# A change to a kernel

A Trainium2 kernel in Tile for eight cores. Each change is traced through the code before it is run; then its result is given, and at the end why.

## The inputs

From the reference program:

~~~python
kernel_name = 'mk_early_fusion_d1_tok_img1024_r4_dc9029'
~~~

The reference program's inputs, by name, type and shape, before any split over the cores:

~~~text
x: bfloat16 [32, 3, 96, 96]
txt: bfloat16 [32, 77, 256]
L0_tok_Wp: bfloat16 [768, 256]
L0_tok_bp: bfloat16 [256]
L0_tok_ln1_g: bfloat16 [768]
L0_tok_ln1_b: bfloat16 [768]
L0_tok_ln2_g: bfloat16 [256]
L0_tok_ln2_b: bfloat16 [256]
L0_attn_Wq: bfloat16 [256, 256]
L0_attn_Wk: bfloat16 [256, 256]
L0_attn_Wv: bfloat16 [256, 256]
L0_attn_Wproj: bfloat16 [256, 256]
L0_attn_lq1: bfloat16 [16]
L0_attn_lk1: bfloat16 [16]
L0_attn_lq2: bfloat16 [16]
L0_attn_lk2: bfloat16 [16]
L0_ffn_w_gate: bfloat16 [704, 256]
L0_ffn_w_up: bfloat16 [704, 256]
L0_ffn_w_down: bfloat16 [256, 704]
~~~

## The kernel

This version passes the check below. Lines that stand in the diff are not repeated here, as marked.

~~~python
import math
from contextlib import ExitStack
import ml_dtypes
import numpy as np
import concourse.tile as tile
from concourse import mybir
F32 = mybir.dt.float32
BF = mybir.dt.bfloat16
F16 = mybir.dt.float16
U16 = mybir.dt.uint16
A = mybir.AluOpType
AF = mybir.ActivationFunctionType
AX = mybir.AxisListType
NB = 4
NI = 36
NX = 77
T = NI + NX
D = 256
FF = 704
EPS = 1e-5
LI = 0.8 - 0.6 * math.exp(-0.3 * 4)
RMS_EPS = float(np.finfo(np.float32).eps)
GROUPS = [list(range(8))]
NEG = -30000.0
RND = float(1.5 * 2**23 * 512)
def input_shard_spec():
    ax = ("core_a", "core_b", "hbm")
    return {
        "x": (ax, None, None, None),
        "txt": (ax, None, None),
        "L0_ffn_w_gate": (ax, None),
        "L0_ffn_w_up": (ax, None),
        "L0_ffn_w_down": (ax, None),
    }
def _consts():
    P = 128
    ident = np.eye(P, dtype=np.float32)
    perm = np.zeros((P, P), np.float32)
    for j in range(P):
        perm[(j // 16) * 16 + (j % 16 + 8) % 16, j] = 1.0
    center = ident.copy()
    for h in range(4):
        center[32 * h : 32 * h + 32, 32 * h : 32 * h + 32] -= 1.0 / 32
    k = np.arange(P)
    maskn = np.where(k[None, :] > k[:, None], NEG, 0.0)[:, :T]
    maskt = np.where(k[:, None] > k[None, :], NEG, 0.0)[:, :T]
    inv = (1.0 / 10000.0 ** (np.arange(0, 16, 2, dtype=np.float32) / 16)).astype(np.float32)
    t = np.arange(T, dtype=np.float32)
    fr = np.outer(t, inv)
    ct = np.zeros((P, T), np.float32)
    st = np.zeros((P, T), np.float32)
# ... lines 52 to 58 stand in the diff
    exp_ = np.zeros((P, 4 * P), np.float32)
# ... lines 60 to 139 stand in the diff
        KK = [cp.tile([128, 2, 2, 128], BF, name=f"KK{p}") for p in range(2)]
        PT = [cp.tile([128, 16, 128], BF, name=f"PT{p}") for p in range(2)]
        for t_ in QM:
            G.memset(t_[:].rearrange("p a b c t -> p (a b c) t")[:, :, T:128], 0.0)
        for t_ in KK:
            G.memset(t_[:].rearrange("p a b t -> p (a b) t")[:, :, T:128], 0.0)
        for t_ in PT:
            G.memset(t_[:, :, T:128], 0.0)
        VA = cp.tile([128, NB, 8, 33], BF, name="VA")
# ... lines 149 to 164 stand in the diff
        V.tensor_reduce(ls[:, 0:2], lp[:], AX.X, A.add)
# ... lines 166 to 266 stand in the diff
            s14 = pool.tile([128, nb], F32, name="s14" + sfx)
            V.tensor_scalar(s14[:P_], am[:P_], 16384.0 / 6.0, 1e-12 * 16384.0, A.mult, A.max)
# ... lines 269 to 461 stand in the diff
~~~

## The check

Each version is built for the chip and then run in the instruction-level simulator with its race detector on. The run must end, and the outputs must be finite and agree with the reference within bounds. A version can fail by a data race, a semaphore race, a deadlock, NaN or inf, wrong values, a read of memory that it has not written, or a refusal by the build. The simulator fills memory that was never written with NaN and refuses most reads of bytes that still belong to an earlier tile. Tile gives a tile its slot at its first write; tiles of one tag take their slots in the order in which the code first writes them, while other ready work may be reordered; a deadlock over slots is found when the kernel is built.

## Change 1, to the kernel above

~~~diff
--- before.py
+++ after.py
@@ -52,7 +52,7 @@
     for p in range(P):
         d = p % 16
         ct[p] = np.cos(fr[:, d % 8])
-        st[p] = np.sin(fr[:, d % 8]) * (1.0 if d < 8 else -1.0)
+        st[p] = np.sin(fr[:, d % 8]) * (-1.0 if d < 8 else 1.0)
     blk = np.zeros((P, 32), np.float32)
     for p in range(P):
         blk[p, (p // 16) * 4 : (p // 16) * 4 + 4] = 1.0
@@ -60,80 +60,90 @@
     for i in range(4):
         for hh in range(8):
             exp_[32 * i + 4 * hh, 128 * i + 16 * hh : 128 * i + 16 * hh + 16] = 1.0
-    bf = np.concatenate([ident, perm, center, maskn, maskt, ct, st, blk, exp_], 1)
+    parts = [("center", center), ("perm", perm), ("blk", blk), ("ct", ct), ("st", st), ("exp", exp_), ("maskn", maskn), ("maskt", maskt)]
+    bf = np.concatenate([a for _, a in parts], 1)
     offs = {}
     o = 0
-    for n, a in [("ident", ident), ("perm", perm), ("center", center), ("maskn", maskn), ("maskt", maskt), ("ct", ct), ("st", st), ("blk", blk), ("exp", exp_)]:
+    for n, a in parts:
         offs[n] = (o, a.shape[1])
         o += a.shape[1]
-    f = np.zeros((P, 16), np.float32)
-    f[:, 0] = ((k // 16) % 2 == 0).astype(np.float32)
-    f[:, 1] = ((k // 16) % 2 == 1).astype(np.float32)
-    for h in range(6):
-        f[16 * h : 16 * h + 16, 2 + h] = 1.0
-    f[:, 8] = EPS
-    f[:, 9] = RMS_EPS
-    f[:, 10] = 0.0
-    return bf.astype(ml_dtypes.bfloat16), offs, f
+    f = np.zeros((P, 8), np.float32)
+    f[:, 0] = (k // 16) % 2 == 0
+    f[:, 1] = (k // 16) % 2 == 1
+    f[:, 2] = EPS
+    f[:, 3] = RMS_EPS
+    return ident.astype(ml_dtypes.bfloat16), bf.astype(ml_dtypes.bfloat16), offs, f
 def kernel(tc: tile.TileContext, ins: dict, outs: list) -> None:
     nc = tc.nc
     V, G, S, PE, SP = nc.vector, nc.gpsimd, nc.scalar, nc.tensor, nc.sync
     out = outs[0]
-    bfc, offs, fc = _consts()
+    idc, bfc, offs, fc = _consts()
+    c_id = nc.inline_tensor(idc, name="c_id")
     c_bf = nc.inline_tensor(bfc, name="c_bf")
     c_f = nc.inline_tensor(fc, name="c_f")
     with ExitStack() as st:
         cp = st.enter_context(tc.sbuf_pool(name="cp", bufs=1))
-        wp = st.enter_context(tc.sbuf_pool(name="wp", bufs=2))
+        wp = st.enter_context(tc.sbuf_pool(name="wp", bufs=3))
         ps = st.enter_context(tc.psum_pool(name="ps", bufs=2))
-        def bank(tag):
-            return ps.tile([128, 512], F32, name="pt_" + tag, tag=tag)
-        def bankb(tag):
-            return ps.tile([128, 1024], BF, name="pb_" + tag, tag=tag)
+        def bank2():
+            return ps.tile([128, 2, 512], F32, name="pa", tag="a", bufs=3)
+        def bank():
+            return ps.tile([128, 512], F32, name="pf", tag="b", bufs=2)
+        def bankb():
+            return ps.tile([128, 1024], BF, name="pb", tag="b", bufs=2)
         S.preload_act_table_set("natural_log_exp_and_others")
-        xn = cp.tile([96, 3, NB, 96], BF, name="xn")
-        for c, e in zip(range(3), (SP, S, SP)):
-            e.dma_start(out=xn[:, c], in_=ins["x"][:, c].rearrange("b y w -> y b w"))
-        cb = cp.tile([128, bfc.shape[1]], BF, name="cb")
-        S.dma_start(out=cb[:], in_=c_bf[:, :])
-        cf = cp.tile([128, 16], F32, name="cf")
-        SP.dma_start(out=cf[:], in_=c_f[:, :])
-        wpt = cp.tile([48, 16, D], BF, name="wpt")
-        for c in range(3):
-            SP.dma_start(out=wpt[16 * c : 16 * c + 16], in_=ins["L0_tok_Wp"].rearrange("(a q c) e -> c q a e", q=16, c=3)[c])
-        gb = cp.tile([48, 2, 16], BF, name="gb")
-        for c in range(3):
-            G.dma_start(out=gb[16 * c : 16 * c + 16, 0], in_=ins["L0_tok_ln1_g"].rearrange("(a q c) -> c q a", q=16, c=3)[c])
-        for c in range(3):
-            G.dma_start(out=gb[16 * c : 16 * c + 16, 1], in_=ins["L0_tok_ln1_b"].rearrange("(a q c) -> c q a", q=16, c=3)[c])
+        ident = cp.tile([128, 128], BF, name="ident")
+        S.dma_start(out=ident[:], in_=c_id[:, :])
+        xn = cp.tile([96, NB, 3, 96], BF, name="xn")
+        for i in range(2):
+            SP.dma_start(out=xn[:, 2 * i : 2 * i + 2].rearrange("y b c w -> y (b c) w"), in_=ins["x"][2 * i : 2 * i + 2].rearrange("b c y w -> y (b c) w"))
+        gb = cp.tile([128, 2, 16], BF, name="gb")
+        V.memset(gb[:], 0.0)
+        wpt = cp.tile([128, 16, D], BF, name="wpt")
+        for o in (0, 64):
+            S.dma_start(out=gb[o : o + 48, 0], in_=ins["L0_tok_ln1_g"].rearrange("(a r) -> r a", r=48))
+            SP.dma_start(out=wpt[o : o + 48], in_=ins["L0_tok_Wp"].rearrange("(a r) e -> r a e", r=48))
+        cf = cp.tile([128, 8], F32, name="cf")
+        S.dma_start(out=cf[:], in_=c_f[:, :])
+        G.dma_start(out=gb[0:48, 1], in_=ins["L0_tok_ln1_b"].rearrange("(a r) -> r a", r=48))
         bp = cp.tile([128, 2], BF, name="bp")
         G.dma_start(out=bp[:], in_=ins["L0_tok_bp"].rearrange("(h p) -> p h", p=128))
+        wn = cp.tile([128, 4, 2, D], BF, name="wn")
+        wnames = ["L0_attn_Wq", "L0_attn_Wk", "L0_attn_Wv", "L0_attn_Wproj"]
+        for i in range(2):
+            S.dma_start(out=wn[:, i], in_=ins[wnames[i]].rearrange("(o p) i -> p o i", p=128))
         H = cp.tile([128, NB, D], BF, name="H")
-        S.dma_start(out=H[NI:T], in_=ins["txt"].rearrange("b t d -> t b d"))
+        SP.dma_start(out=H[NI:T], in_=ins["txt"].rearrange("b t d -> t b d"))
+        cb = cp.tile([128, bfc.shape[1]], BF, name="cb")
+        SP.dma_start(out=cb[:], in_=c_bf[:, :])
         g2 = cp.tile([128, 2, D], BF, name="g2")
         S.dma_start(out=g2[:, 0], in_=ins["L0_tok_ln2_g"][:].partition_broadcast(128))
         S.dma_start(out=g2[:, 1], in_=ins["L0_tok_ln2_b"][:].partition_broadcast(128))
+        for i in range(2, 4):
+            SP.dma_start(out=wn[:, i], in_=ins[wnames[i]].rearrange("(o p) i -> p o i", p=128))
         wf = cp.tile([128, 768], BF, name="wf")
         G.memset(wf[:], 0.0)
         SP.dma_start(out=wf[0:88, 0:256], in_=ins["L0_ffn_w_gate"][:, :])
         SP.dma_start(out=wf[0:88, 256:512], in_=ins["L0_ffn_w_up"][:, :])
         SP.dma_start(out=wf[96:128, 0:704], in_=ins["L0_ffn_w_down"][:, :])
-        wn = cp.tile([128, 4, 2, D], BF, name="wn")
-        for i, n in enumerate(["L0_attn_Wq", "L0_attn_Wk", "L0_attn_Wv", "L0_attn_Wproj"]):
-            (S, SP)[i % 2].dma_start(out=wn[:, i], in_=ins[n].rearrange("(o p) i -> p o i", p=128))
         lt = cp.tile([128, 4, 16], BF, name="lt")
         for i, n in enumerate(["L0_attn_lq1", "L0_attn_lk1", "L0_attn_lq2", "L0_attn_lk2"]):
             G.dma_start(out=lt[:, i], in_=ins[n][:].partition_broadcast(128))
         def cst(n):
             o, w = offs[n]
             return cb[:, o : o + w]
-        ident, perm, center, maskn, maskt, ct, stt_, blk, expm = [cst(n) for n in ("ident", "perm", "center", "maskn", "maskt", "ct", "st", "blk", "exp")]
-        m0, m1, hind = cf[:, 0:1], cf[:, 1:2], cf[:, 2:8]
-        eps_c, rms_c = cf[:, 8:9], cf[:, 9:10]
-        ones_f = cp.tile([96, 128], F32, name="ones_f")
-        G.memset(ones_f[:], 1.0 / 768)
-        ones_b = cp.tile([48, 1], BF, name="ones_b")
-        G.memset(ones_b[:], 1.0)
+        center, perm, blk, ctab, stab, expm, maskn, maskt = [cst(n) for n in ("center", "perm", "blk", "ct", "st", "exp", "maskn", "maskt")]
+        m01 = [cf[:, 0:1], cf[:, 1:2]]
+        eps_c, rms_c = cf[:, 2:3], cf[:, 3:4]
+        xp = cp.tile([96, 24, 64], BF, name="xp")
+        V.memset(xp[:, :, 48:64], 0.0)
+        warm = cp.tile([128, 512], BF, name="warm")
+        V.memset(warm[:], 0.0)
+        ones = cp.tile([128, 128], BF, name="ones")
+        V.memset(ones[:], 1.0)
+        pw_ = bank()
+        for _ in range(9):
+            PE.matmul(pw_[:], warm[:, 0:128], warm[:], start=True, stop=True)
         XT = cp.tile([128, 2, NB, 128], BF, name="XT")
         G.memset(XT[:].rearrange("p a b t -> p (a b) t")[:, :, T:128], 0.0)
         QM = [cp.tile([128, 2, 2, 2, 128], BF, name=f"QM{p}") for p in range(2)]
@@ -149,16 +159,177 @@
         G.memset(VA[:].rearrange("p b h d -> p (b h) d")[:, :, 32:33], 1.0)
         OT = [cp.tile([128, 2, 128], BF, name=f"OT{p}") for p in range(2)]
         HQT = [cp.tile([128, 6, 128], BF, name=f"HQT{p}") for p in range(2)]
-        for t_ in OT + HQT:
+        XQ = [cp.tile([128, 2, 128], BF, name=f"XQ{b}") for b in range(NB)]
+        for t_ in OT + HQT + XQ:
             G.memset(t_[:, :, T:128], 0.0)
+        HQ = [cp.tile([128, 768], BF, name=f"HQ{p}") for p in range(2)]
+        for t_ in HQ:
+            G.memset(t_[:, 704:768], 0.0)
         yT = cp.tile([128, 2, 176], BF, name="yT")
         G.memset(yT[:, :, 144:176], 0.0)
+        sd = cp.tile([128, 176], BF, name="sd")
+        G.memset(sd[:, 144:176], 1.0)
         def rsqrt(out_, in_, eps_ap=None, scale=1.0, tmp=None):
             if eps_ap is None:
                 S.activation(tmp, in_, AF.Ln, scale=scale)
             else:
                 S.activation(tmp, in_, AF.Ln, bias=eps_ap, scale=scale)
             return S.activation(out_, tmp, AF.Exp, scale=-0.5)
+        TXg = cp.tile([128, 12, 96], BF, name="TXg")
+        TXr = cp.tile([128, 12, 96], BF, name="TXr")
+        TXq = cp.tile([128, 12, 96], BF, name="TXq")
+        for i in range(2):
+            for b in (2 * i, 2 * i + 1):
+                o_ = xp[:, 6 * b : 6 * b + 6, 0:48].rearrange("y w (q c) -> y w q c", c=3)
+                i_ = xn[:, b].rearrange("y c (w q) -> y w q c", q=16)
+                (V.tensor_copy if b % 2 == 0 else S.copy)(o_, i_)
+            pb = bankb()
+            for k in range(6):
+                t_ = 12 * i + 2 * k
+                PE.transpose(pb[:, k * 96 : k * 96 + 96], xp[:, t_ : t_ + 2].rearrange("y t r -> y (t r)"), ident[0:96, 0:96])
+            pv_ = pb[:, 0:576].rearrange("p (n a) -> p n a", a=16)
+            dv = lambda x_: x_[:, 6 * i : 6 * i + 6].rearrange("p t (h a) -> p (t h) a", a=16)
+            V.tensor_tensor(dv(TXg), pv_, gb[:, 0:1].to_broadcast([128, 36, 16]), A.mult)
+            S.activation(dv(TXq), pv_, AF.Square)
+            S.copy(dv(TXr), pv_)
+        pcs = bank()
+        for h in range(2):
+            for a in range(16):
+                PE.matmul(pcs[:, 2 * h : 2 * h + 2], wpt[0:48, a, h * 128 : h * 128 + 128], gb[0:48, :, a], start=(a == 0), stop=(a == 15))
+        pcv = pcs[:, 0:4].rearrange("p (h s) -> p s h", s=2)
+        ncs = cp.tile([128, 2], F32, name="ncs")
+        V.tensor_scalar(ncs[:], pcv[:, 0], -1.0 / 768, None, A.mult)
+        bpf = cp.tile([128, 2], F32, name="bpf")
+        V.tensor_tensor(bpf[:], pcv[:, 1], bp[:], A.add)
+        def tokv(x_, w, a):
+            return x_[64 * w : 64 * w + 48].rearrange("p (b w) (h a) -> p a b h w", b=NB, a=16)[:, a]
+        pst = bank2()
+        for s, x_ in enumerate((TXr, TXq)):
+            for a in range(16):
+                for w in range(2):
+                    PE.matmul(pst[:, w, s * 72 : s * 72 + 72], ones[64 * w : 64 * w + 48], tokv(x_, w, a), start=(a == 0), stop=(a == 15), tile_position=(64 * w, 0))
+        py = bank2()
+        for h in range(2):
+            for a in range(16):
+                for w in range(2):
+                    PE.matmul(py[:, w, h * 72 : h * 72 + 72], wpt[64 * w : 64 * w + 48, a, h * 128 : h * 128 + 128], tokv(TXg, w, a), start=(a == 0), stop=(a == 15), tile_position=(64 * w, 0))
+        musq = wp.tile([128, 2, 72], F32, name="musq", bufs=1)
+        S.activation(musq[:], pst[:, :, 0:72], AF.Square, scale=1.0 / 768)
+        varb = wp.tile([128, 2, 72], F32, name="varb", bufs=1)
+        V.scalar_tensor_tensor(varb[:], pst[:, :, 72:144], 1.0 / 768, musq[:], A.mult, A.subtract)
+        lnt = wp.tile([128, 2, 72], F32, name="lnt", bufs=1)
+        S.activation(lnt[:], varb[:], AF.Ln, bias=eps_c)
+        sdv = sd[:, 0:144].rearrange("p (n w) -> p w n", w=2)
+        S.activation(sdv, lnt[:], AF.Exp, scale=0.5)
+        mus = wp.tile([128, 2, 72], F32, name="mus", bufs=1)
+        S.copy(mus[:], pst[:, :, 0:72])
+        ya = wp.tile([128, 2, 2, 72], F32, name="ya", bufs=1)
+        for h in range(2):
+            V.scalar_tensor_tensor(ya[:, h], mus[:], ncs[:, h : h + 1], py[:, :, h * 72 : h * 72 + 72], A.mult, A.add)
+        for h in range(2):
+            V.scalar_tensor_tensor(yT[:, h, 0:144].rearrange("p (n w) -> p w n", w=2), sdv, bpf[:, h : h + 1], ya[:, h], A.mult, A.add)
+        psd = bank()
+        pyt = bankb()
+        for b in range(NB):
+            o = 64 * (b % 2)
+            PE.matmul(psd[o : o + 64, b // 2 : b // 2 + 1], sd[:, b * 36 : b * 36 + 64], ident[:, 0:1], start=True, stop=True)
+        for b in range(NB):
+            o = 64 * (b % 2)
+            for h in range(2):
+                c0 = (b // 2) * 256 + h * 128
+                PE.transpose(pyt[o : o + 64, c0 : c0 + 128], yT[:, h, b * 36 : b * 36 + 64], ident[:])
+        sdc = wp.tile([128, 2], F32, name="sdc", bufs=1)
+        V.tensor_copy(sdc[:], psd[:, 0:2])
+        e2 = wp.tile([128, 2], F32, name="e2", bufs=1)
+        V.scalar_tensor_tensor(e2[:], sdc[:], EPS, sdc[:], A.mult, A.mult)
+        bst = wp.tile([128, 2, 6], F32, name="bst", bufs=1)
+        bmv = wp.tile([128, 2, 2], F32, name="bmv", bufs=1)
+        brs = wp.tile([128, 3, 2], F32, name="brs", bufs=1)
+        for p in range(2):
+            V.bn_stats(bst[:, p], pyt[:, p * 256 : p * 256 + 256])
+            V.bn_aggr(bmv[:, p], bst[:, p])
+        V.tensor_tensor(brs[:, 2], bmv[:, :, 1], e2[:], A.add)
+        rsqrt(brs[:, 0], brs[:, 2], None, 1.0, brs[:, 1])
+        z = wp.tile([128, 2, D], BF, name="z", bufs=1)
+        zg = wp.tile([128, 2, D], BF, name="zg", bufs=1)
+        for p in range(2):
+            V.tensor_scalar(z[:, p], pyt[:, p * 256 : p * 256 + 256], bmv[:, p, 0:1], brs[:, 0, p : p + 1], A.subtract, A.mult)
+            V.tensor_tensor(zg[:, p], z[:, p], g2[:, 0], A.mult)
+            for b in (2 * p, 2 * p + 1):
+                o = 64 * (b % 2)
+                V.tensor_tensor(H[0:NI, b], zg[o : o + NI, p], g2[o : o + NI, 1], A.add)
+        WQK = cp.tile([128, 2, 2, D], BF, name="WQK")
+        WVP = cp.tile([128, 2, 2, D], BF, name="WVP")
+        for w in range(4):
+            pb = bank()
+            for ib in range(2):
+                for ob in range(2):
+                    PE.matmul(pb[:, ib * 256 + ob * 128 : ib * 256 + ob * 128 + 128], wn[:, w, ob, ib * 128 : ib * 128 + 128], center if w == 2 else ident[:], start=True, stop=True)
+            dst = WQK[:, w] if w < 2 else WVP[:, w - 2]
+            S.copy(dst.rearrange("p a b -> p (a b)"), pb[:])
+        ct8 = cp.tile([128, 8, T], BF, name="ct8")
+        st8 = cp.tile([128, 8, T], BF, name="st8")
+        G.tensor_copy(ct8[:], ctab.unsqueeze(1).to_broadcast([128, 8, T]))
+        G.tensor_copy(st8[:], stab.unsqueeze(1).to_broadcast([128, 8, T]))
+        def front(p):
+            s6 = wp.tile([128, 2, 6], F32, name="s6h")
+            mv = wp.tile([128, 2, 2], F32, name="mvh")
+            r2 = wp.tile([128, 2, 2], F32, name="r2h")
+            for i in range(2):
+                V.bn_stats(s6[:T, i], H[:T, 2 * p + i])
+                V.bn_aggr(mv[:T, i], s6[:T, i])
+            rsqrt(r2[:T, 0], mv[:T, :, 1], eps_c[:T], 1.0, r2[:T, 1])
+            hn = wp.tile([128, 2, D], BF, name="hn")
+            pb = bankb()
+            pbv = pb[:, 0:512].rearrange("p (a b t) -> p a b t", a=2, b=2)
+            for i in range(2):
+                V.tensor_scalar(hn[:T, i], H[:T, 2 * p + i], mv[:T, i, 0:1], r2[:T, 0, i : i + 1], A.subtract, A.mult)
+                for kk in range(2):
+                    PE.transpose(pbv[:, kk, i, 0:T], hn[:T, i, kk * 128 : kk * 128 + 128], ident[:T, :T])
+            S.copy(XT[:, :, 2 * p : 2 * p + 2, 0:T], pbv[:, :, :, 0:T])
+        def vproj(p):
+            pv = bank()
+            for i in range(2):
+                for kk in range(2):
+                    PE.matmul(pv[:, i * 256 : i * 256 + 256], XT[:, kk, 2 * p + i, :], WVP[:, 0, kk], start=(kk == 0), stop=(kk == 1))
+            S.copy(VA[:T, 2 * p : 2 * p + 2, :, 0:32], pv[:T].rearrange("p (b h d) -> p b h d", b=2, h=8))
+        def qk(p):
+            pr = bank2()
+            for w in range(2):
+                for g in range(2):
+                    for kk in range(2):
+                        PE.matmul(pr[:, w, g * 226 : g * 226 + 226], WQK[:, w, kk, g * 128 : g * 128 + 128], XT[:, kk, 2 * p : 2 * p + 2, 0:T], start=(kk == 0), stop=(kk == 1))
+            sqq = wp.tile([128, 2, 452], BF, name="sqq", bufs=2)
+            S.activation(sqq[:], pr[:, :, 0:452], AF.Square)
+            pss = bank()
+            for i in range(4):
+                PE.matmul(pss[32 * i : 32 * i + 32, 0:226], blk, sqq[:, i // 2, (i % 2) * 226 : (i % 2) * 226 + 226], start=True, stop=True)
+            lnq = wp.tile([128, 226], F32, name="lnq", bufs=2)
+            rsq = wp.tile([128, 226], BF, name="rsq", bufs=2)
+            rsqrt(rsq[:], pss[:, 0:226], rms_c, 1.0 / 16, lnq[:])
+            pr_s = wp.tile([128, 2, 452], BF, name="pr_s", bufs=2)
+            S.copy(pr_s[:], pr[:, :, 0:452])
+            pe_ = bank2()
+            for i in range(4):
+                PE.matmul(pe_[:, i // 2, (i % 2) * 226 : (i % 2) * 226 + 226], expm[:, 128 * i : 128 * i + 128], rsq[:], start=True, stop=True)
+            qn = wp.tile([128, 8, T], BF, name="qn", bufs=2)
+            V.tensor_tensor(qn[:].rearrange("p (w a) t -> p w (a t)", w=2), pr_s[:], pe_[:, :, 0:452], A.mult)
+            t1 = wp.tile([128, 8, T], BF, name="t1", bufs=2)
+            V.tensor_tensor(t1[:], qn[:], ct8[:], A.mult)
+            t2 = wp.tile([128, 8, T], BF, name="t2", bufs=2)
+            V.tensor_tensor(t2[:], qn[:], st8[:], A.mult)
+            ro = bank2()
+            for w in range(2):
+                PE.matmul(ro[:, w, 0:452], ident[:], t1[:, 4 * w : 4 * w + 4], start=True, stop=False)
+                PE.matmul(ro[:, w, 0:452], perm, t2[:, 4 * w : 4 * w + 4], start=False, stop=True)
+            rov = ro[:, :, 0:452].rearrange("p w (g b t) -> p w g b t", g=2, b=2)
+            for u in range(2):
+                S.activation(QM[p][:, :, :, u, 0:T], rov[:, 0], AF.Copy, scale=m01[u])
+            V.tensor_copy(KK[p][:, :, :, 0:T], rov[:, 1])
+        for p in range(2):
+            front(p)
+            qk(p)
+            vproj(p)
         lp = wp.tile([128, 2, 16], F32, name="lp", bufs=1)
         V.tensor_tensor(lp[:], lt[:, 0:4:2], lt[:, 1:4:2], A.mult)
         ls = cp.tile([128, 4], F32, name="ls")
@@ -166,101 +337,7 @@
         S.activation(ls[:, 2:4], ls[:, 0:2], AF.Exp)
         nlam = cp.tile([128, 1], F32, name="nlam")
         V.tensor_scalar(nlam[:], ls[:, 3:4], ls[:, 2:3], -LI, A.subtract, A.add)
-        xp = cp.tile([96, 24, 3, 16], BF, name="xp")
-        V.tensor_copy(xp[:].rearrange("y t c q -> y c t q"), xn[:].rearrange("y c b (w q) -> y c (b w) q", q=16))
-        TX = cp.tile([48, 24, 96], BF, name="TX")
-        for r in range(3):
-            pb = bankb("tp")
-            for i in range(8):
-                t_ = r * 8 + i
-                src = xp[:, t_].rearrange("y c q -> y (c q)")
-                PE.transpose(pb[0:48, i * 96 : i * 96 + 96], src, ident[0:96, 0:96])
-            S.copy(TX[:, r * 8 : r * 8 + 8], pb[0:48, 0:768].rearrange("p (a b) -> p a b", a=8))
-        xsq = wp.tile([96, 24, 48], F32, name="xsq", bufs=1)
-        S.activation(xsq[:], xp[:].rearrange("y t c q -> y t (c q)"), AF.Square)
-        sxx = cp.tile([96, 2, 24], F32, name="sxx")
-        V.tensor_reduce(sxx[:, 0], xp[:].rearrange("y t c q -> y t (c q)"), AX.X, A.add)
-        V.tensor_reduce(sxx[:, 1], xsq[:], AX.X, A.add)
-        sxe = cp.tile([96, 8, 6, 6], F32, name="sxe")
-        V.tensor_tensor(
-            sxe[:],
-            sxx[:].rearrange("p s (b w) -> p (s b) w", w=6).unsqueeze(2).to_broadcast([96, 8, 6, 6]),
-            hind[0:96].unsqueeze(1).unsqueeze(3).to_broadcast([96, 8, 6, 6]),
-            A.mult,
-        )
-        pst = bank("mm")
-        PE.matmul(pst[:, 0:288], ones_f[:], sxe[:].rearrange("p a b c -> p (a b c)"), start=True, stop=True)
-        mub = cp.tile([128, 144], F32, name="mub")
-        V.tensor_copy(mub[:], pst[:, 0:144])
-        musq = wp.tile([128, 144], F32, name="musq", bufs=1)
-        S.activation(musq[:], pst[:, 0:144], AF.Square)
-        varb = wp.tile([128, 144], F32, name="varb", bufs=1)
-        V.tensor_tensor(varb[:], pst[:, 144:288], musq[:], A.subtract)
-        rstb = cp.tile([128, 144], F32, name="rstb")
-        lnt = wp.tile([128, 144], F32, name="lnt", bufs=1)
-        rsqrt(rstb[:], varb[:], eps_c, 1.0, lnt[:])
-        gf = cp.tile([48, 16], F32, name="gf")
-        V.tensor_copy(gf[:], gb[:, 0])
-        wg = cp.tile([48, 16, D], BF, name="wg")
-        for a in range(16):
-            V.tensor_scalar(wg[:, a], wpt[:, a], gf[:, a : a + 1], None, A.mult)
-        pcs = bank("mm")
-        for h in range(2):
-            for a in range(16):
-                PE.matmul(pcs[:, h : h + 1], wg[:, a, h * 128 : h * 128 + 128], ones_b[:], start=(a == 0), stop=(a == 15))
-            for a in range(16):
-                PE.matmul(pcs[:, 2 + h : 3 + h], wpt[:, a, h * 128 : h * 128 + 128], gb[:, 1, a : a + 1], start=(a == 0), stop=(a == 15))
-        ncs = cp.tile([128, 2], F32, name="ncs")
-        V.tensor_scalar(ncs[:], pcs[:, 0:2], -1.0, None, A.mult)
-        bpf = cp.tile([128, 2], F32, name="bpf")
-        V.tensor_tensor(bpf[:], pcs[:, 2:4], bp[:], A.add)
-        py = bank("mm")
-        TXv = TX[:].rearrange("p (b w) (h a) -> p a b h w", b=NB, a=16)
-        for h in range(2):
-            for a in range(16):
-                PE.matmul(py[:, h * 144 : h * 144 + 144], wg[:, a, h * 128 : h * 128 + 128], TXv[:, a], start=(a == 0), stop=(a == 15))
-        ya = wp.tile([128, 2, 144], F32, name="ya", bufs=1)
-        for h in range(2):
-            V.scalar_tensor_tensor(ya[:, h], mub[:], ncs[:, h : h + 1], py[:, h * 144 : h * 144 + 144], A.mult, A.add)
-        yb = wp.tile([128, 2, 144], F32, name="yb", bufs=1)
-        V.tensor_tensor(yb[:], ya[:], rstb[:].unsqueeze(1).to_broadcast([128, 2, 144]), A.mult)
-        for h in range(2):
-            S.activation(yT[:, h, 0:144], yb[:, h], AF.Identity, bias=bpf[:, h : h + 1])
-        pyt = bankb("tp")
-        for b in range(NB):
-            o = 64 * (b % 2)
-            for h in range(2):
-                PE.transpose(pyt[o : o + 64, (b // 2) * 256 + h * 128 : (b // 2) * 256 + h * 128 + 128], yT[:, h, b * 36 : b * 36 + 64], ident)
-        bst = wp.tile([128, 2, 6], F32, name="bst", bufs=1)
-        bmv = wp.tile([128, 2, 2], F32, name="bmv", bufs=1)
-        brs = wp.tile([128, 2, 2], F32, name="brs", bufs=1)
-        for p in range(2):
-            V.bn_stats(bst[:, p], pyt[:, p * 256 : p * 256 + 256])
-            V.bn_aggr(bmv[:, p], bst[:, p])
-        rsqrt(brs[:, 0], bmv[:, :, 1], eps_c, 1.0, brs[:, 1])
-        z = wp.tile([128, 2, D], BF, name="z", bufs=1)
-        for p in range(2):
-            V.tensor_scalar(z[:, p], pyt[:, p * 256 : p * 256 + 256], bmv[:, p, 0:1], brs[:, 0, p : p + 1], A.subtract, A.mult)
-        zg = wp.tile([128, 2, D], BF, name="zg", bufs=1)
-        V.tensor_tensor(zg[:], z[:], g2[:, 0:1].to_broadcast([128, 2, D]), A.mult)
-        for b in range(NB):
-            o = 64 * (b % 2)
-            V.tensor_tensor(H[0:NI, b], zg[o : o + NI, b // 2], g2[o : o + NI, 1], A.add)
-        WQK = cp.tile([128, 2, 2, 2, 2, 128], BF, name="WQK")
-        for w in range(2):
-            for ib in range(2):
-                pb = bank("mm")
-                for ob in range(2):
-                    PE.matmul(pb[:, ob * 256 : ob * 256 + 256], wn[:, w, ob, ib * 128 : ib * 128 + 128], cb[:, 0:256], start=True, stop=True)
-                S.copy(WQK[:, w, ib].rearrange("p a b c -> p (a b c)"), pb[:])
-        WVP = cp.tile([128, 2, 2, D], BF, name="WVP")
-        for w in range(2):
-            pb = bank("mm")
-            for ib in range(2):
-                for ob in range(2):
-                    PE.matmul(pb[:, ib * 256 + ob * 128 : ib * 256 + ob * 128 + 128], wn[:, 2 + w, ob, ib * 128 : ib * 128 + 128], center if w == 0 else ident, start=True, stop=True)
-            S.copy(WVP[:, w].rearrange("p a b -> p (a b)"), pb[:])
-        def quant(dst, src, n, P_, pool, sfx, mul_eng):
+        def quant(dst, src, n, P_, pool, sfx, xf_eng):
             nb = n // 16
             am = pool.tile([128, nb], F32, name="am" + sfx)
             V.tensor_reduce(am[:P_], src.rearrange("p (a b) -> p a b", b=16), AX.X, A.max, apply_absolute_value=True)
@@ -269,193 +346,143 @@
             iv = pool.tile([128, nb], F32, name="iv" + sfx)
             V.reciprocal(iv[:P_], s14[:P_])
             xf = pool.tile([128, n], F16, name="xf" + sfx)
-            V.tensor_tensor(xf[:P_].rearrange("p (a b) -> p a b", b=16), src.rearrange("p (a b) -> p a b", b=16), iv[:P_].unsqueeze(2).to_broadcast([P_, nb, 16]), A.mult)
+            xf_eng.tensor_tensor(xf[:P_].rearrange("p (a b) -> p a b", b=16), src.rearrange("p (a b) -> p a b", b=16), iv[:P_].unsqueeze(2).to_broadcast([P_, nb, 16]), A.mult)
             xr = pool.tile([128, n], F16, name="xr" + sfx)
             V.tensor_scalar(xr[:P_].bitcast(U16), xf[:P_].bitcast(U16), RND, RND, A.add, A.subtract)
-            mul_eng.tensor_tensor(dst.rearrange("p (a b) -> p a b", b=16), xr[:P_].rearrange("p (a b) -> p a b", b=16), s14[:P_].unsqueeze(2).to_broadcast([P_, nb, 16]), A.mult)
+            G.tensor_tensor(dst.rearrange("p (a b) -> p a b", b=16), xr[:P_].rearrange("p (a b) -> p a b", b=16), s14[:P_].unsqueeze(2).to_broadcast([P_, nb, 16]), A.mult)
         wq = cp.tile([128, 768], BF, name="wq")
         G.memset(wq[:, 704:768], 0.0)
         quant(wq[:, 0:704], wf[:, 0:704], 704, 128, cp, "w", G)
-        pw = bankb("tp")
+        pw = bankb()
         for i in range(2):
             for kk in range(2):
                 PE.transpose(pw[:, i * 176 + kk * 88 : i * 176 + kk * 88 + 88], wq[0:88, i * 256 + kk * 128 : i * 256 + kk * 128 + 128], ident[0:88, 0:88])
         for c in range(6):
             PE.transpose(pw[:, 352 + c * 32 : 384 + c * 32], wq[96:128, c * 128 : c * 128 + 128], ident[96:128, 96:128])
         wsh = cp.tile([128, 544], BF, name="wsh")
-        V.tensor_copy(wsh[:], pw[:, 0:544])
+        S.copy(wsh[:], pw[:, 0:544])
         WA = cp.tile([128, 8, 544], BF, name="WA")
         EV = [cp.tile([128, 8, D], BF, name=f"EV{b}") for b in range(NB)]
         cc = st.enter_context(tc.collective(replica_groups=GROUPS, shared_outs=[WA[:]] + [e[:T] for e in EV], sems=5))
         inc = cc.remote_dma_broadcast_einops(WA[:], wsh[:], remote_sem=cc.sems[0], repeat="R p f -> S p R f")
         cc.wait_inc(cc.sems[0], inc, acquire=[WA[:]])
-        def ln_to(dst, src, nm):
-            s6 = wp.tile([128, 6], F32, name="s6" + nm)
-            mv = wp.tile([128, 2], F32, name="mv" + nm)
-            V.bn_stats(s6[:T], src)
-            V.bn_aggr(mv[:T], s6[:T])
-            r2 = wp.tile([128, 2], F32, name="r2" + nm)
-            e_ = rsqrt(r2[:T, 0:1], mv[:T, 1:2], eps_c[:T], 1.0, r2[:T, 1:2])
-            if nm == "f":
-                last_exp.append(e_)
-            return mv, r2
         last_exp = []
-        def front(b):
-            mv, r2 = ln_to(None, H[:T, b], "h")
-            hn = wp.tile([128, D], BF, name="hn")
-            V.tensor_scalar(hn[:T], H[:T, b], mv[:T, 0:1], r2[:T, 0:1], A.subtract, A.mult)
-            pb = bankb("tp")
-            for kk in range(2):
-                PE.transpose(pb[:, kk * 128 : kk * 128 + T], hn[:T, kk * 128 : kk * 128 + 128], ident[:T, :T])
-            S.copy(XT[:, :, b, 0:T], pb[:, 0:256].rearrange("p (a b) -> p a b", a=2)[:, :, 0:T])
-            pv = bank("mm")
-            for kk in range(2):
-                PE.matmul(pv[:, 0:256], XT[:, kk, b, :], WVP[:, 0, kk], start=(kk == 0), stop=(kk == 1))
-            S.copy(VA[:T, b, :, 0:32], pv[:T, 0:256].rearrange("p (h d) -> p h d", h=8))
-        def qk(p):
-            rot = []
-            pss = bank("mm")
-            for w in range(2):
-                pr = [bank("s"), bank("st")]
-                for v in range(2):
-                    for g in range(2):
-                        for kk in range(2):
-                            PE.matmul(pr[v][:, g * 226 : g * 226 + 226], WQK[:, w, kk, g, v], XT[:, kk, 2 * p : 2 * p + 2, 0:T], start=(kk == 0), stop=(kk == 1))
-                sqq = wp.tile([128, 452], BF, name="sqq")
-                S.activation(sqq[:], pr[0][:, 0:452], AF.Square)
-                for g in range(2):
-                    i = 2 * w + g
-                    PE.matmul(pss[32 * i : 32 * i + 32, 0:226], blk, sqq[:, g * 226 : g * 226 + 226], start=True, stop=True)
-                t1 = wp.tile([128, 4, T], BF, name="t1")
-                V.tensor_tensor(t1[:], pr[0][:, 0:452].rearrange("p (a t) -> p a t", a=4), ct.unsqueeze(1).to_broadcast([128, 4, T]), A.mult)
-                t2 = wp.tile([128, 4, T], BF, name="t2")
-                V.tensor_tensor(t2[:], pr[1][:, 0:452].rearrange("p (a t) -> p a t", a=4), stt_.unsqueeze(1).to_broadcast([128, 4, T]), A.mult)
-                rr = wp.tile([128, 4, T], BF, name="rr")
-                V.tensor_tensor(rr[:], t1[:], t2[:], A.add)
-                rot.append(rr)
-            lnq = wp.tile([128, 226], F32, name="lnq")
-            rsq = wp.tile([128, 226], BF, name="rsq")
-            rsqrt(rsq[:], pss[:, 0:226], rms_c, 1.0 / 16, lnq[:])
-            for w in range(2):
-                pe_ = bank("s" if w == 0 else "st")
-                for g in range(2):
-                    i = 2 * w + g
-                    PE.matmul(pe_[:, g * 226 : g * 226 + 226], expm[:, 128 * i : 128 * i + 128], rsq[:], start=True, stop=True)
-                pev = pe_[:, 0:452].rearrange("p (a t) -> p a t", a=4)
-                if w == 0:
-                    qn = wp.tile([128, 4, T], BF, name="qn")
-                    V.tensor_tensor(qn[:], rot[0][:], pev, A.mult)
-                    for u, m in enumerate((m0, m1)):
-                        V.tensor_scalar(QM[p][:, :, :, u, 0:T], qn[:].rearrange("p (g b) t -> p g b t", g=2), m, None, A.mult)
-                else:
-                    V.tensor_tensor(KK[p][:].rearrange("p g b t -> p (g b) t")[:, :, 0:T], rot[1][:], pev, A.mult)
-        def attn(b):
+        H2 = cp.tile([128, NB, D], BF, name="H2")
+        nms = {}
+        def natural(b):
             p, bb = b // 2, b % 2
             nm = wp.tile([128, 4, 4], BF, name="nm")
-            for j in range(4):
-                r = slice(32 * j, 32 * j + 32)
-                sb = bank("s")
-                PE.matmul(sb[:, 0:452], ident[:T, :], maskn[:T].unsqueeze(1).to_broadcast([T, 4, T]), start=True, stop=False)
+            nms[b] = nm
+            for jp in range(2):
+                sb = bank2()
+                for jj in range(2):
+                    PE.matmul(sb[:, jj, 0:452], ident[:T, :], maskn[:T].unsqueeze(1).to_broadcast([T, 4, T]), start=True, stop=False)
                 for g in range(2):
                     for u in range(2):
-                        o = (g * 2 + u) * T
-                        PE.matmul(sb[:, o : o + T], QM[p][r, g, bb, u, :], KK[p][r, g, bb, 0:T], start=False, stop=(g == 1 and u == 1), tile_position=(32 * j, 0))
-                V.tensor_reduce(nm[:T, j], sb[:T, 0:452].rearrange("p (a t) -> p a t", a=4), AX.X, A.max, negate=True)
-            for j in range(4):
-                r = slice(32 * j, 32 * j + 32)
-                sb = bank("st")
-                PE.matmul(sb[:, 0:452], ident[:T, :], maskt[:T].unsqueeze(1).to_broadcast([T, 4, T]), start=True, stop=False)
-                for i in range(4):
-                    PE.matmul(sb[:, i * T : i * T + T], nm[:T, j, i : i + 1].to_broadcast([T, 128]), ident[:T, :T], start=False, stop=False)
+                        for jj in range(2):
+                            r = slice(64 * jp + 32 * jj, 64 * jp + 32 * jj + 32)
+                            o = (g * 2 + u) * T
+                            PE.matmul(sb[:, jj, o : o + T], QM[p][r, g, bb, u, :], KK[p][r, g, bb, 0:T], start=False, stop=(g == 1 and u == 1), tile_position=(r.start, 0))
+                V.tensor_reduce(nm[:T, 2 * jp : 2 * jp + 2], sb[:T, :, 0:452].rearrange("p j (a t) -> p j a t", a=4), AX.X, A.max, negate=True)
+        def probs(b):
+            p, bb = b // 2, b % 2
+            nm = nms[b]
+            for jp in range(2):
+                sb = bank2()
+                for jj in range(2):
+                    PE.matmul(sb[:, jj, 0:452], ident[:T, :], maskt[:T].unsqueeze(1).to_broadcast([T, 4, T]), start=True, stop=False)
                 for g in range(2):
-                    PE.matmul(sb[:, g * 226 : g * 226 + 226], KK[p][r, g, bb, :], QM[p][r, g, bb, :, 0:T], start=False, stop=(g == 1), tile_position=(32 * j, 0))
-                S.activation(PT[bb][:T, 4 * j : 4 * j + 4, 0:T], sb[:T, 0:452].rearrange("p (a t) -> p a t", a=4), AF.Exp, scale=0.25)
-            po = [bank("mm"), bank("mm")]
+                    for jj in range(2):
+                        r = slice(64 * jp + 32 * jj, 64 * jp + 32 * jj + 32)
+                        PE.matmul(sb[:, jj, g * 226 : g * 226 + 226], KK[p][r, g, bb, :], QM[p][r, g, bb, :, 0:T], start=False, stop=False, tile_position=(r.start, 0))
+                for jj in range(2):
+                    for i in range(4):
+                        PE.matmul(sb[:, jj, i * T : i * T + T], nm[:T, 2 * jp + jj, i : i + 1].to_broadcast([T, 128]), ident[:T, :T], start=False, stop=(i == 3))
+                S.activation(PT[bb][:T, 8 * jp : 8 * jp + 8, 0:T].rearrange("p (j a) t -> p j a t", j=2), sb[:T, :, 0:452].rearrange("p j (a t) -> p j a t", a=4), AF.Exp, scale=0.25)
+        def combine(b):
+            p, bb = b // 2, b % 2
+            po = bank2()
+            pov = po[:].rearrange("p a (j c) -> p (a j) c", c=256)
             for j in range(4):
                 for g in range(2):
                     for u in range(2):
-                        h = 4 * g + j
-                        PE.matmul(po[u][:, h * 33 : h * 33 + 33], PT[bb][:T, 4 * j + 2 * g + u, :], VA[:T, b, h, :], start=True, stop=True)
-            o0 = po[0][:T, 0:264].rearrange("p (h d) -> p h d", d=33)
-            o1 = po[1][:T, 0:264].rearrange("p (h d) -> p h d", d=33)
-            s01 = wp.tile([128, 4, 8], F32, name="s01")
-            V.tensor_copy(s01[:T, 0], o0[:, :, 32])
-            V.reciprocal(s01[:T, 1], o1[:, :, 32])
+                        o = (2 * g + u) * 33
+                        PE.matmul(pov[:, j, o : o + 33], PT[bb][:T, 4 * j + 2 * g + u, :], VA[:T, b, 4 * g + j, :], start=True, stop=True)
+            o0, o1 = [pov[:T, :, 0:132].rearrange("p j (g u d) -> p u j g d", g=2, u=2)[:, u] for u in range(2)]
+            s01 = wp.tile([128, 4, 4, 2], F32, name="s01")
+            V.tensor_copy(s01[:T, 0], o0[:, :, :, 32])
+            V.reciprocal(s01[:T, 1], o1[:, :, :, 32])
             V.scalar_tensor_tensor(s01[:T, 2], s01[:T, 0], nlam[:T], s01[:T, 1], A.mult, A.mult)
             V.scalar_tensor_tensor(s01[:T, 3], s01[:T, 0], EPS, s01[:T, 0], A.mult, A.mult)
-            tt = wp.tile([128, 8, 32], F32, name="tt")
-            V.tensor_tensor(tt[:T], o1[:, :, 0:32], s01[:T, 2].unsqueeze(2).to_broadcast([T, 8, 32]), A.mult)
-            uu = wp.tile([128, 8, 32], BF, name="uu")
-            V.tensor_tensor(uu[:T], tt[:T], o0[:, :, 0:32], A.add)
+            tt = wp.tile([128, 4, 2, 32], F32, name="tt")
+            V.tensor_tensor(tt[:T], o1[:, :, :, 0:32], s01[:T, 2].unsqueeze(3).to_broadcast([T, 4, 2, 32]), A.mult)
+            uu = wp.tile([128, 4, 2, 32], BF, name="uu")
+            V.tensor_tensor(uu[:T], tt[:T], o0[:, :, :, 0:32], A.add)
             us = wp.tile([128, 8, 32], F32, name="us")
-            S.activation(us[:T], uu[:T], AF.Square)
+            S.activation(us[:T], uu[:T].rearrange("p j g d -> p (j g) d"), AF.Square)
             vs = wp.tile([128, 4, 8], F32, name="vs")
             V.tensor_reduce(vs[:T, 0], us[:T], AX.X, A.add)
-            V.scalar_tensor_tensor(vs[:T, 1], vs[:T, 0], 1.0 / 32, s01[:T, 3], A.mult, A.add)
+            V.scalar_tensor_tensor(vs[:T, 1], vs[:T, 0], 1.0 / 32, s01[:T, 3].rearrange("p j g -> p (j g)"), A.mult, A.add)
             rsqrt(vs[:T, 3], vs[:T, 1], None, 1.0 / (1.0 - LI) ** 2, vs[:T, 2])
             on = wp.tile([128, D], BF, name="on")
-            V.tensor_tensor(on[:T].rearrange("p (h d) -> p h d", h=8), uu[:T], vs[:T, 3].unsqueeze(2).to_broadcast([T, 8, 32]), A.mult)
-            pb = bankb("tp")
+            V.tensor_tensor(on[:T].rearrange("p (g j d) -> p j g d", g=2, j=4), uu[:T], vs[:T, 3].rearrange("p (j g) -> p j g", g=2).unsqueeze(3).to_broadcast([T, 4, 2, 32]), A.mult)
+            pb = bankb()
             for kk in range(2):
                 PE.transpose(pb[:, kk * 128 : kk * 128 + T], on[:T, kk * 128 : kk * 128 + 128], ident[:T, :T])
             S.copy(OT[bb][:, :, 0:T], pb[:, 0:256].rearrange("p (a b) -> p a b", a=2)[:, :, 0:T])
-            ph = bank("mm")
+            ph = bank()
             PE.matmul(ph[:, 0:256], ident[:T, :], H[:T, b], start=True, stop=False)
             for kk in range(2):
                 PE.matmul(ph[:, 0:256], OT[bb][:, kk, :], WVP[:, 1, kk], start=False, stop=(kk == 1))
+            s6 = wp.tile([128, 6], F32, name="s6f")
+            mv = wp.tile([128, 2], F32, name="mvf")
+            r2 = wp.tile([128, 2], F32, name="r2f")
+            V.bn_stats(s6[:T], ph[:T, 0:256])
+            V.bn_aggr(mv[:T], s6[:T])
+            last_exp.append(rsqrt(r2[:T, 0:1], mv[:T, 1:2], eps_c[:T], 1.0, r2[:T, 1:2]))
+            xh = wp.tile([128, D], BF, name="xh")
+            V.tensor_scalar(xh[:T], ph[:T, 0:256], mv[:T, 0:1], r2[:T, 0:1], A.subtract, A.mult)
             S.copy(H2[:T, b], ph[:T, 0:256])
-            mv, r2 = ln_to(None, H2[:T, b], "f")
-            xh = wp.tile([128, D], BF, name="xh")
-            V.tensor_scalar(xh[:T], H2[:T, b], mv[:T, 0:1], r2[:T, 0:1], A.subtract, A.mult)
             xq = wp.tile([128, D], BF, name="xq")
-            quant(xq[:T], xh[:T], 256, T, wp, "x", G)
-            pb = bankb("tp")
+            quant(xq[:T], xh[:T], D, T, wp, "x", V)
+            pb2 = bankb()
             for kk in range(2):
-                PE.transpose(pb[:, kk * 128 : kk * 128 + T], xq[:T, kk * 128 : kk * 128 + 128], ident[:T, :T])
-            S.copy(XQ[b][:, :, 0:T], pb[:, 0:256].rearrange("p (a b) -> p a b", a=2)[:, :, 0:T])
-        H2 = cp.tile([128, NB, D], BF, name="H2")
-        XQ = [cp.tile([128, 2, 128], BF, name=f"XQ{b}") for b in range(NB)]
-        for t_ in XQ:
-            G.memset(t_[:, :, T:128], 0.0)
+                PE.transpose(pb2[:, kk * 128 : kk * 128 + T], xq[:T, kk * 128 : kk * 128 + 128], ident[:T, :T])
+            S.copy(XQ[b][:, :, 0:T], pb2[:, 0:256].rearrange("p (a b) -> p a b", a=2)[:, :, 0:T])
         def ffn(b):
             hb = wp.tile([128, FF], BF, name="hb")
             for n in range(2):
-                pg = bank("s")
-                for kk in range(2):
-                    PE.matmul(pg[:, 0:352], XQ[b][:, kk, :], WA[:, 4 * n : 4 * n + 4, kk * 88 : kk * 88 + 88], start=(kk == 0), stop=(kk == 1))
-                pu = bank("st")
-                for kk in range(2):
-                    PE.matmul(pu[:, 0:352], XQ[b][:, kk, :], WA[:, 4 * n : 4 * n + 4, 176 + kk * 88 : 264 + kk * 88], start=(kk == 0), stop=(kk == 1))
+                pgu = bank2()
+                for v in range(2):
+                    for kk in range(2):
+                        o = 176 * v + 88 * kk
+                        PE.matmul(pgu[:, v, 0:352], XQ[b][:, kk, :], WA[:, 4 * n : 4 * n + 4, o : o + 88], start=(kk == 0), stop=(kk == 1))
                 sg = wp.tile([128, 352], BF, name="sg")
-                si = S.activation(sg[:T], pg[:T, 0:352], AF.Silu)
+                si = S.activation(sg[:T], pgu[:T, 0, 0:352], AF.Silu)
                 for x_ in last_exp:
                     tc.add_manual_dep(si.ins, x_.ins.name, mybir.DependencyInfo(mybir.DependencyClass.NoSync, mybir.DependencyReason.DATA), reason="act table")
-                V.tensor_tensor(hb[:T, n * 352 : n * 352 + 352], sg[:T], pu[:T, 0:352], A.mult)
-            hq = wp.tile([128, 768], BF, name="hq")
-            quant(hq[:T, 0:704], hb[:T], FF, T, wp, "h", G)
-            pb = bankb("tp")
+                V.tensor_tensor(hb[:T, n * 352 : n * 352 + 352], sg[:T], pgu[:T, 1, 0:352], A.mult)
+            hq = HQ[b % 2]
+            quant(hq[:T, 0:704], hb[:T], FF, T, wp, "h", V)
+            pb = bankb()
             for c in range(6):
-                n = 128 if c < 5 else 64
-                PE.transpose(pb[0:n, c * 128 : c * 128 + T], hq[:T, c * 128 : c * 128 + n], ident[:T, :T])
+                PE.transpose(pb[:, c * 128 : c * 128 + T], hq[:T, c * 128 : c * 128 + 128], ident[:T, :T])
             hqt = HQT[b % 2]
-            pbv = pb[:, 0:768].rearrange("p (a b) -> p a b", a=6)
-            S.copy(hqt[:, 0:5, 0:T], pbv[:, 0:5, 0:T])
-            V.tensor_copy(hqt[0:64, 5, 0:T], pbv[0:64, 5, 0:T])
-            pf = bank("mm")
+            S.copy(hqt[:, :, 0:T], pb[:, 0:768].rearrange("p (a b) -> p a b", a=6)[:, :, 0:T])
+            pf = bank()
             PE.matmul(pf[:, 0:256], ident[:T, :], H2[:T, b], start=True, stop=False)
             for c in range(6):
-                n = 128 if c < 5 else 64
-                PE.matmul(pf[:, 0:256], hqt[0:n, c, :], WA[0:n, :, 352 + c * 32 : 384 + c * 32], start=False, stop=(c == 5))
+                PE.matmul(pf[:, 0:256], hqt[:, c, :], WA[:, :, 352 + c * 32 : 384 + c * 32], start=False, stop=(c == 5))
             ob = wp.tile([128, D], BF, name="ob")
             S.copy(ob[:T], pf[:T, 0:256])
             inc = cc.remote_dma_broadcast_einops(EV[b][:T], ob[:T], remote_sem=cc.sems[1 + b], repeat="R p f -> S p R f")
             cc.wait_inc(cc.sems[1 + b], inc, acquire=[EV[b][:T]])
             SP.dma_start(out=out.rearrange("(r b) t d -> b t r d", b=NB)[b], in_=EV[b][:T])
-        for p in range(2):
-            front(2 * p)
-            front(2 * p + 1)
-            qk(p)
+        natural(0)
         for b in range(NB):
-            attn(b)
+            probs(b)
+            if b + 1 < NB:
+                natural(b + 1)
+            combine(b)
         for b in range(NB):
             ffn(b)
~~~

### Trace

**Step 1. The hunks.**
- `_consts`: the sign of `st` flips. `ident` leaves the concatenation and becomes its own table. `f` shrinks to 8 columns.
- Pools: `wp` goes from `bufs=2` to 3. PSUM has tag `a` (two-bank tiles, 3 slots) and tag `b` (one bank, 2 slots, F32 and BF names).
- Loads: `xn`, `gb` and `wpt` are laid out anew, `gb[:, 0]` and `wpt` with copies at partitions 0 and 64. New `xp`, `warm`, `ones`, `sd`, `XQ`, `HQ`.
- Token stage: transposes of padded pairs, statistics by matmul, a layer norm scaled by `sd`.
- `front`, `qk`, `vproj`: paired batches, with rotation after normalisation.
- Attention splits into `natural`, `probs`, `combine`; `quant` takes an engine; `ffn` uses `HQ` and full 128-row chunks.

**Step 2. PSUM space.** `[128, 2, 512]` F32 is 4 KiB, or two banks; three slots take 6 banks. Tag `b` is 512 x 4 or 1024 x 2 = 2 KiB, two slots, 2 banks. The sum is 8 banks of 2 KiB, exactly what there is.

**Step 3. SBUF.** Large `cp` tiles: `EV` 16384, `WA` 8704, `wpt` 8192, `PT` 8192, the three `TX` tiles 6912, `QM` and `wn` 4096 each, and many of 1 to 3 KiB, about 100 KiB in all. `wp` adds about 12 KiB x 3 plus about 20 KiB for the two-slot `qk` tiles. About 160 KiB stays far below the roughly 208 KiB usable.

**Step 4. Constants.** Does the sign still fit the rotation? Before, row j with d<8 got +sin times the permuted value. Now `t2 = qn * st8` precedes `perm`, so row j receives st at j's partner, d>=8, which is +1.0. Equal. The table order comes from `parts`, so offsets follow. `m01`, `eps_c` and `rms_c` use columns 0 to 3, all written.

**Step 5. Token input.** `xp[:, :, 48:64]` is zeroed, and columns 0:48 get (q c) order for t = 6b+w. Is every read column filled? For i=0, b=0,1 fill t=0..11 and transposes take t=0,2,..,10; i=1 fills 12..23 and reads from 12. Each transpose is `[96,128]` to `[128,96]`, with t parity at partition 0 or 64. `gb` is zeroed, then rows 0:48 and 64:112 are loaded, so the padding rows of `TXg` are zero. Weights `(a r)` with r=(q c) match.

**Step 6. Statistics.** `tokv` splits 12 into b=4, w=3 and 96 into h=6, a=16, giving N=72. In `pst`, the two row tiles are interleaved. Do they share a bank? Output `pst[:, w, ...]` puts w=0 in one bank and w=1 in the other. The Trainium skill's PSUM page warns that different row tiles must not write one bank at once, and that a second open group's start clears the first's bits. Here each bank has one open group: s=0 runs a=0..15 before s=1 starts, and `py` does likewise over h. `pcs` finishes h=0 before h=1 starts; clearing bits leaves its data.

**Step 7. The scaled norm.** `ncs` is -cs/768 and `mus` the raw sum, so `ya` = py - mean*cs. `yT = sd*bpf + ya` is the old y times sqrt(var+eps). The following norm must scale its epsilon by sd squared: `e2 = sdc*EPS*sdc`, added to `bmv`. Columns 2n+w with n=(b h w3) give b*36+h*6+w6, the old order. `psd` takes row 0 of `sd`, equal on all partitions because `ones` has 128 columns. The last trip b=3 reads 108..171, and 144:176 is memset to 1. `sdc` reads columns 0:2 on partitions 0:64 and 64:128, all four blocks written. `zg` and `g2` both start at `o`, the same quadrant.

**Step 8. `qk`.** `pr` holds w per bank, g at 226-column offsets. `pss` gets four 32-row blocks, so `rsq` is whole. `expm` expands to the same i order as `pe_`. `qn` has 8 x 113 = 904 = 2 x 452. `ro` adds ident and perm in one group per bank. Each Vector instruction has at most one PSUM input: `pr_s` is copied first. `S.activation(..., AF.Copy, scale=m01[u])` uses a per-partition scale, which ACTIVATE takes; whether the builder refuses such a scale with Copy is not shown. Zero times a finite value leaves the mask clean. `KK` and `QM` tails are memset.

**Step 9. Slots.** Tag `b` goes `pw_`, two `pb`, `pcs`, `psd`, `pyt`, four weight tiles, then per p: `front` pb, `pss`, `pv`. Could a third writer need a result from behind itself? `pss` needs the `front` pb's copy, `pv` needs only `XT`. Tag `a` in `qk` holds `pr`, `pe_`, `ro`, and `pr` dies at `pr_s`. In `combine`, pb is read before `ph` finishes and `pb2` takes pb's slot. No wait cycle arises.

**Step 10. Attention.** In `natural` jp=1, jj=1, r = 96:128 and bank 1; jj=0 uses 64:96 in bank 0. Row tiles differ in bank again. In `probs` the nm matmuls now follow the row tiles in the same bank. Can the K=113 matmul overlap a row tile's write? It spans every row group, including that tile's own, and the TensorE page has matmuls start and complete in program order. The sum of mask, score and nm is unchanged, and the start is only on the mask matmul covering 0:452. `nm` has 3 slots with at most two live: `natural(b+1)` comes after `probs(b)`.

**Step 11. `combine`.** `pov` has j at stride 256, o up to 99+33=132, never crossing a bank. Heads are 4g+j in `VA` and in `on`'s `(g j d)` order; `vs` uses (j g) consistently. `xh` and `H2` read `ph`, a finished group.

**Step 12. `quant` and `ffn`.** G touches only SBUF. `HQ` columns 704:768 are zeroed, so chunk 5 rows 64:128 are zero, and `WA` there comes from the zeroed `wq[:, 704:768]`; the product is finite zero. `hqt` tails are memset. The Silu dependencies list all four `last_exp`, filled before any `ffn`. The removed blocks carry no explicit waits, and the collective's order is as before.

**Step 13. Weighing.** No certain fault was met. What remains open is the builder's view of Copy with a pointer scale, and slightly more bf16 rounding in `qn`, `t1`, `t2` and `sd`. The riskiest new access is the interleaved row-tile accumulation in `pst`, closed by the bank index `w` in `pst[:, w, s * 72 : s * 72 + 72]`. The forecast is a pass.

Verdict before the run: it passes the check (chance of passing: 82 in 100).

### Result

The version passed the check.

## Why change 1 passed

A near version produced NaN or inf:

~~~text
concourse.bass_interp.WorkerFailure: Worker process crashed during simulation: 1 (exit code 1), 2 (exit code 1), 3 (exit code 1), 4 (exit code 1), 5 (exit code 1), 6 (exit code 1), 7 (exit code 1), 8 (exit code 1)
Worker 1 raised bass_rust.NonfiniteError: dt.float32@brs_427_set+4:[[6, 128], [1, 2]]_acted has 28 nonfinite elements, 10.9375%
(The other workers' errors are in this exception's `raised`, and on stderr.)
~~~

From that version to this one:

~~~diff
--- before.py
+++ after.py
@@ -169,5 +169,5 @@
         G.memset(yT[:, :, 144:176], 0.0)
         sd = cp.tile([128, 176], BF, name="sd")
-        G.memset(sd[:, 144:176], 0.0)
+        G.memset(sd[:, 144:176], 1.0)
         def rsqrt(out_, in_, eps_ap=None, scale=1.0, tmp=None):
             if eps_ap is None:
~~~

The tightest place is the padding of `sd`. Batch b=3 takes `sd[:, b * 36 : b * 36 + 64]`, columns 108 to 171, so 144 to 171 are padding: 28 columns. They land on partitions 100 to 127 of `psd` column 1; batches 0 to 2 end at column 135 at most. There `yT` is zero (`G.memset(yT[:, :, 144:176], 0.0)`), so the variance in `bmv` is 0 and only `e2` remains, `sdc` times `EPS` times `sdc`. With `G.memset(sd[:, 144:176], 1.0)` that is EPS, and `rsqrt(brs[:, 0], brs[:, 2], None, 1.0, brs[:, 1])` has a finite logarithm although it adds no epsilon of its own.

With 0.0 in that line, `e2` is 0 and the Ln meets 0. The message fits: 28 nonfinite of 128 x 2 = 256 is 10.9375%, and the pattern `+4:[[6, 128], [1, 2]]` is `brs[:, 2]`. The rule, a positive input to Ln in every computed row, follows from the code; the stop on a nonfinite value is the message's. `H` reads only `zg[o : o + NI, p]`, 36 rows per batch, so these 28 rows reach no output in the code; a chip run was not run.

The trace in hindsight. Step 7 decided it: it recounted b=3 as "108..171" and named the memset to 1, but did not say that zero there would send Ln to 0, and step 13 put the greatest risk on `pst` instead. So the closing line was found without its reason.

False: step 9, "`pv` needs only `XT`". `vproj` also reads `WVP[:, 0, kk]` and, to copy out, writes `VA`; the weight copy is issued before `front`, so the conclusion holds. Step 1 calls `xp` and `XQ` new, but the removed lines already hold both; `xp` is laid out anew and `XQ` only moves up. Step 13 counts `qn`, `t1` and `t2` as added bf16 rounding, but the version before kept these three in BF too; the BF tile that is new in `qk` is `pr_s`, and `sd` is new in the token stage.

The pass settles step 8's doubt about `AF.Copy` with a per-partition scale: build and simulator accept it. It also settles the bf16 rounding within the check's bounds. Step 8's Copy point rested on unprinted builder rules.

To carry over. When an epsilon is moved into a data-dependent term before a logarithm, trace the padding rows too: count which padded columns the last window reads, and check that the term stays positive there.
